# A change to a kernel

A Trainium2 kernel in raw Bass. Each change is traced through the code before it is run; then its result is given, and at the end why.

## The inputs

From the reference program:

~~~python
kernel_name = 'mk_seq_postln_d2_jaxref_r8_a2d4ea'
~~~

The reference program's inputs, by name, type and shape:

~~~text
L0_attn_x: float32 [8, 256, 256]
L0_attn_W_in: float32 [1024, 256]
L0_attn_conv_w: float32 [512, 1, 4]
L0_attn_conv_b: float32 [512]
L0_attn_W_out: float32 [256, 512]
L0_attn_W_mlp1: float32 [1024, 256]
L0_attn_W_mlp2: float32 [256, 1024]
L0_ffn_gate_w: float32 [32, 256]
L0_ffn_Wg: float32 [32, 256, 96]
L0_ffn_Wu: float32 [32, 256, 96]
L0_ffn_Wd: float32 [32, 96, 256]
L0_ffn_cWg: float32 [16, 256, 128]
L0_ffn_cWu: float32 [16, 256, 128]
L0_ffn_cWd: float32 [16, 128, 256]
L1_attn_Wq: float32 [256, 2048]
L1_attn_bq: float32 [2048]
L1_attn_Wk: float32 [256, 512]
L1_attn_bk: float32 [512]
L1_attn_Wv: float32 [256, 512]
L1_attn_bv: float32 [512]
L1_attn_Wo: float32 [2048, 256]
L1_attn_bo: float32 [256]
L1_ffn_gate_weight: float32 [16, 256]
L1_ffn_gate_up_weights: float32 [16, 352, 256]
L1_ffn_down_weights: float32 [16, 256, 176]
L1_ffn_shared_gate_up: float32 [704, 256]
L1_ffn_shared_down: float32 [256, 352]
~~~

## The kernel

This version passes the check below. Parts that the changes do not touch are left out, as marked.

~~~python
from contextlib import ExitStack
import numpy as np
import concourse.bass as bass
from concourse import mybir
ALU = mybir.AluOpType
ACT = mybir.ActivationFunctionType
AX_X = mybir.AxisListType.X
F32 = mybir.dt.float32
F32R = mybir.dt.float32r
BF16 = mybir.dt.bfloat16
U32 = mybir.dt.uint32
U16 = mybir.dt.uint16
P = 128
D = 256
DC = D // P
N_TOK = 8 * 256
SEQ = 256
BLK = 512
N_BLK = N_TOK // BLK
BPH = 2
N_HALF = N_BLK // BPH
TT = BLK // P
D_IN = 512
CT = D_IN // P
TAPS = 4
D_MLP = 4 * D
MT = D_MLP // P
# ... lines 28 to 34 left out
NE = 32
SMALL = 0.05
HEADS, DH, KV = 16, 128, 4
GRP = HEADS // KV
VP = 4
SCALE = float(1.0 / np.sqrt(np.float32(DH)))
# ... lines 41 to 43 left out
def build_program(nc, xT, w_mix, conv_wb, gw0, gw1, moe_w, sel, w_att, att_b, ident_d, outT):
    with ExitStack() as keep:
# ... lines 46 to 48 left out
        def sem(name):
            return keep.enter_context(nc.semaphore(name))
        xh = sb("xh", [P, DC, N_TOK], F32R)
        xl = sb("xl", [P, DC, N_TOK], F32R)
# ... lines 53 to 55 left out
        mean_w = sb("mean_w", [P, P])
        half_c = sb("half_c", [P, 1])
        one_c = sb("one_c", [P, 1])
        iota_f = sb("iota_f", [P, NE])
        ln_r = [sb(f"ln_r{i}", [P, DC, BLK]) for i in range(2)]
# ... lines 61 to 64 left out
        convw = sb("convw", [P, CT, TAPS + 1])
        attb = sb("attb", [P, HEADS + KV + KV + DC])
        gwr = sb("gwr", [P, 2, DC, NE])
        gwh = sb("gwh", [P, 2, DC, NE], F32R)
        gwl = sb("gwl", [P, 2, DC, NE], F32R)
# ... lines 70 to 84 left out
        W_MIX = DC * 2 * D_IN + CT * D + DC * D_MLP + MT * D
# ... lines 86 to 88 left out
        with ExitStack() as phase:
            stack.append(phase)
            mixh = sb("mixh", [P, W_MIX], F32R)
            mixl = sb("mixl", [P, W_MIX], F32R)
# ... lines 93 to 98 left out
        with ExitStack() as tables:
# ... lines 100 to 103 left out
            with ExitStack() as phase:
                stack.append(phase)
                xp = [sb(f"xp{i}", [P, 2, SEQ + TAPS - 1]) for i in range(2)]
                cacc = [sb(f"cacc{i}", [P, 2, SEQ]) for i in range(2)]
                sxc = sb("sxc", [P, BLK])
                sz = [sb(f"sz{i}", [P, BLK]) for i in range(2)]
# ... lines 110 to 149 left out
        ps = keep.enter_context(nc.psum_tensor("ps", [P, 8, BLK], F32))
        STAT = 7
        def f32(ap):
            return ap.bitcast(F32)
# ... lines 154 to 164 stand in the diff
        n_sum = sem("n_sum")
        n_stat = sem("n_stat")
        n_in = sem("n_in")
        n_pow = sem("n_pow")
# ... lines 169 to 176 left out
        l_xh = sem("l_xh")
        l_xl = sem("l_xl")
        pad_zero = sem("pad_zero")
        xp_mm = sem("xp_mm")
# ... lines 181 to 186 stand in the diff
        y_hi = sem("y_hi")
        y_lo = sem("y_lo")
        mix_out = sem("mix_out")
        x1_done = sem("x1_done")
# ... lines 191 to 245 left out
        R1, R2, LN = "first", "second", "layer"
        LAST = N_BLK - 1
        order = [(R1, 0), (R1, 1)]
        for b in range(N_BLK):
            order += [(LN, b - 1)] * (b >= 1) + [(R2, b)] * (b < LAST) + [(R1, b + 2)] * (b + 2 < N_BLK) + [(R2, LAST)] * (b == LAST - 1)
        order += [(LN, k) for k in range(N_BLK - 1, 4 * N_BLK)]
        rank = {norm: n for n, norm in enumerate(order)}
        r_rank = {norm: n for n, norm in enumerate(x for x in order if x[0] != LN)}
        LN_OFF = rank[(LN, N_BLK)] - N_BLK
        def ln_rank(k):
            return rank[(LN, k)] if isinstance(k, int) else k + LN_OFF
        def r_of(k):
            if not isinstance(k, int):
# ... lines 259 to 268 stand in the diff
        def att_norms(b):
            if isinstance(b, int) and b == 0:
                k = 2 * N_BLK - 2
                return {3: k, 8: k + 1}, {4: k, 11: k + 1}, {7: k, 12: k + 1}
# ... lines 273 to 278 left out
        RAWW = 1024
        N_RAW_A = W_MIX // RAWW
# ... lines 281 to 322 left out
        def first_tile(phase_d, half):
            return (N_HALF * TILES_0 + half * TILES_1) if phase_d else half * TILES_0
        block = keep.enter_context(nc.Block())
        @block.sync
# ... lines 327 to 333 stand in the diff
            x_load(a_x, 0, ax_in)
            mix_load(0)
            mix_load(1)
            sp.dma_start(ident[:], ident_d).then_inc(const_in, 16)
            sp.dma_start(convw[:], conv_wb).then_inc(const_in, 16)
            sp.dma_start(attb[:], att_b).then_inc(const_in, 16)
            sp.dma_start(gwr[:, 0], gw0).then_inc(const_in, 16)
            sp.dma_start(gwr[:, 1], gw1).then_inc(const_in, 16)
            mix_load(2)
            x_load(a_xr, 0, axr_in)
            sp.wait_ge(n_x, rank[(R1, 0)] + 1)
# ... lines 345 to 347 left out
            for b in range(1, N_BLK):
                if b + 1 < N_BLK:
                    sp.wait_ge(n_x, rank[(R1, b)] + 1)
                    x_load(a_x, b + 1, ax_in)
                if b < LAST:
                    sp.wait_ge(l_r, b)
                    x_load(a_xr, b, axr_in)
            def att_load(c):
                if not isinstance(c, int):
                    sp.wait_ge(att_lo, c)
                sp.dma_start(raw[:], w_att[:, bass.ds(c * RAWW, RAWW)]).then_inc(att_in, 16)
            def tile_loads(g, t, s, first=False):
                if not first:
                    sp.wait_ge(w_lo, g - 1)
                sp.dma_start(wraw[s][:], moe_w[t]).then_inc(w_in[s], 16)
                if not first:
                    sp.wait_ge(e_c, BPH * (g - 1))
                sp.dma_start(selt[s][:].bitcast(U16), sel[t]).then_inc(sel_in[s], 16)
            sp.wait_ge(mix_out, N_BLK)
            for half in range(N_HALF):
# ... lines 368 to 377 left out
                sp.wait_ge(e_g, 1)
# ... lines 379 to 387 left out
            sp.wait_ge(e_dn, BPH * N_HALF * TILES_0)
            for b in range(N_BLK):
                if b:
                    sp.wait_ge(v_mm, b * VP)
                sp.wait_ge(l_xl, N_BLK + b + 1)
                sp.dma_start(f32(xbh[:]), f32(xh[:, :, b * BLK:(b + 1) * BLK])).then_inc(xb_in, 16)
                sp.dma_start(f32(xbl[:]), f32(xl[:, :, b * BLK:(b + 1) * BLK])).then_inc(xb_in, 16)
            sp.wait_ge(v_mm, N_BLK * VP)
            sp.wait_ge(s_mm, N_BLK * HEADS)
# ... lines 397 to 404 left out
            for b in range(N_BLK):
                sp.wait_ge(n_x, ln_rank(3 * N_BLK + b) + 1)
                sp.dma_start(outT[:, :, b * BLK:(b + 1) * BLK], r_of(3 * N_BLK + b)[:]).then_inc(store, 16)
            sp.wait_ge(store, 16 * N_BLK)
        @block.gpsimd
        def _(pool):
            def norm_sum(n):
                pool.wait_ge(n_sq, n + 1)
                nc.gpsimd.tensor_tensor(n_sumb[:], n_sqb[:, 0], n_sqb[:, 1], ALU.add).then_inc(n_sum, 1)
            def norm_pow(n):
                pool.wait_ge(n_in, n + 1)
                nc.gpsimd.tensor_tensor(n_powb[:], n_inb[:], half_c[:].broadcast_to([P, TT]), ALU.pow).then_inc(n_pow, 1)
            def norm(n):
                norm_sum(n)
                norm_pow(n)
            def ln_sum(k):
                pool.wait_ge(l_r, k + 1)
                pool.wait_ge(n_stat, ln_rank(k))
                nc.gpsimd.tensor_tensor(n_sumb[:], r_of(k)[:, 0], r_of(k)[:, 1], ALU.add).then_inc(l_sum, 1)
            def ln(k):
                ln_sum(k)
                norm(ln_rank(k))
            def y_low(b, ct):
                pool.wait_ge(y_hi, b * CT + ct + 1)
# ... lines 429 to 439 stand in the diff
                nc.gpsimd.tensor_tensor(res(b)[:], res(b)[:], a_x1[:], ALU.add).then_inc(x01_done, 1)
                norm_pow(rank[(R2, b)])
            for b in range(LAST):
# ... lines 443 to 452 stand in the diff
                return nc.gpsimd.tensor_tensor(out, x, one_c[:].broadcast_to(list(x.shape)), ALU.mult)
            def tile_split(g, s, first=False):
                pool.wait_ge(w_in[s], 8 * (g - s) + 16)
                if not first:
# ... lines 457 to 459 left out
                nc.gpsimd.tensor_tensor(wl[s][:], wraw[s][:], f32(wh[s][:]), ALU.subtract).then_inc(w_lo, 1)
            def att_split(c):
                pool.wait_ge(att_in, 16 * c + 16)
                at = bass.ds(c * RAWW, RAWW)
                pool_round(atth[:, at], raw[:]).then_inc(att_hi, 1)
                pool.wait_ge(att_hi, c + 1)
                nc.gpsimd.tensor_tensor(attl[:, at], raw[:], f32(atth[:, at]), ALU.subtract).then_inc(att_lo, 1)
# ... lines 467 to 505 left out
        def _(act):
            def mix_split_hi(c):
                act.wait_ge(mix_in[c % 2], 16 * (c // 2 + 1))
                nc.scalar.copy(mixh[:, c * RAWW:(c + 1) * RAWW], ln_r[c % 2][:].rearrange("p a b -> p (a b)")).then_inc(mix_hi, 1)
# ... lines 510 to 513 left out
            def rms_hi(i, b):
                act.wait_ge(n_x, rank[(i, b)] + 1)
                if i == R1 and b >= 1:
                    act.wait_ge(z_mm, b * CT)
                if i == R2 and b == LAST:
                    act.wait_ge(z_mm, N_BLK * CT)
                elif i == R2 and b >= 1:
                    act.wait_ge(m1_mm, b * MT)
                nc.scalar.copy((hh[0] if i == R1 else h_of(b)[0])[:], n_sqb[:]).then_inc(r_hh, 1)
            def rms_sq(i, b):
                if i == R1:
                    act.wait_ge(ax_in, 16 * (b + 1))
                else:
                    act.wait_ge(x1_done, b + 1)
                n = rank[(i, b)]
                if n:
                    act.wait_ge(r_hl, r_rank[(i, b)])
                norm_sq(n, a_x if i == R1 else a_x1)
            def ln_sq(k):
                act.wait_ge(l_xc, k + 1)
                norm_sq(ln_rank(k), r_of(k))
            def ln_hi(k, b):
                act.wait_ge(n_x, ln_rank(k) + 1)
# ... lines 537 to 548 stand in the diff
                if b >= 1:
                    act.wait_ge(mix_out, b)
                nc.scalar.copy(yh[:, ct], yt[:]).then_inc(y_hi, 1)
            def relu(b, j):
                act.wait_ge(m1_mm, b * MT + j + 1)
                if b or j >= NR:
                    act.wait_ge(m2_mm, b * MT + j - NR + 1)
                nc.scalar.activation(rh[:, j % NR], ps[:, 4 + j % 3], ACT.Relu).then_inc(m1_hi, 1)
            def routing_out(u, i):
                ne = E0 if u < N_HALF else E1
                act.wait_ge(g_mm, u * BPH + i + 1)
                nc.scalar.copy(lgt[0:ne, i], ps[0:ne, STAT]).then_inc(g_lt, 1)
            def routing_act(u):
                act.wait_ge(g_dif, u + 1)
# ... lines 563 to 570 stand in the diff
            nc.scalar.copy(ident_r[:], ident[:]).then_inc(const_ready, 1)
            nc.scalar.copy(ident_b[:], ident[:]).then_inc(const_ready, 1)
            rms_hi(R1, 0)
            for b in range(-1, N_BLK - 1):
                if b >= 1:
                    ln_sq(b - 1)
                if b >= 0:
                    rms_sq(R2, b)
                if b < 0:
                    mix_split_hi(2)
                    rms_sq(R1, 1)
                xp_out(b + 1, 0)
                z_out(b + 1, 0)
# ... lines 584 to 587 left out
                xp_out(b + 1, 1)
                xc_act(b + 1, 0)
                z_out(b + 1, 1)
                y_high(b + 1, 0)
                if b >= 0:
# ... lines 593 to 632 stand in the diff
                    ln_sq(LAST - 1)
                if j == 6:
                    ln_hi(LAST - 1, LAST - 1)
            def step_silu(n, q):
                act.wait_ge(e_g, n + 1)
                nc.scalar.activation(sg[q][:], ps[:, 4], ACT.Silu).then_inc(e_sg, 1)
            def step_hi(n, q):
                act.wait_ge(e_t2, n + 1)
                nc.scalar.copy(ah[q][:], t2[q][:]).then_inc(e_ah, 1)
# ... lines 642 to 647 left out
            def sums_out(k0, done):
                act.wait_ge(e_dn, done)
                for q in range(BPH):
                    nc.scalar.copy(r_of(k0 + q)[:], ps[:, 2 * q:2 * q + 2]).then_inc(l_r, 1)
# ... lines 652 to 689 left out
            def head_q(b, h):
                act.wait_ge(q_mm, b * HEADS + h + 1)
                nc.scalar.activation(qh[h % 2][:], ps[:, q_bank(b, h)], ACT.Identity, bias=attb[:, h:h + 1]).then_inc(q_hi, 1)
            def head_exp(b, h):
                act.wait_ge(s_neg, b * HEADS + h + 1)
                for t in range(TT):
                    nc.scalar.activation(pr[h % 2][:, t], ps[:, 2 + t // 2, (t % 2) * SEQ:(t % 2 + 1) * SEQ], ACT.Exp,
                                         bias=smx[h % 2][:, t:t + 1], scale=SCALE,
                                         accum_out=ssum[h % 2][:, t:t + 1]).then_inc(s_exp, 1)
            def head_t(b, h):
                act.wait_ge(t_mm, b * HEADS + h + 1)
                nc.scalar.copy(pth[:], ps[:, 4:6].rearrange("p a (k q) -> p a k q", k=2)).then_inc(t_hi, 1)
            def head_o(b, h):
                act.wait_ge(o_mm, b * HEADS + h + 1)
                nc.scalar.activation(oh[:], ps[:, 7], ACT.Identity, bias=attb[:, HEADS + KV + h // GRP:HEADS + KV + h // GRP + 1]).then_inc(o_hi, 1)
            def kv_k(b, k):
                act.wait_ge(k_mm, b * KV + k + 1)
                nc.scalar.activation(kh[k % 2][:], ps[:, 6], ACT.Identity, bias=attb[:, HEADS + k:HEADS + k + 1]).then_inc(k_hi, 1)
            def value(b, g, h):
                act.wait_ge(v_mm, b * VP + g + 1)
                nc.scalar.copy(v_part(vh, g), ps[:, v_bank(b, g)].rearrange("p (t d) -> p t d", t=2)).then_inc(v_hi, 1)
            def att_sums(b):
                act.wait_ge(y_mm, b * HEADS + HEADS)
                for m in range(DC):
                    ins = nc.scalar.activation(ln_r[0][:, m], ps[:, m], ACT.Identity, bias=attb[:, HEADS + 2 * KV + m:HEADS + 2 * KV + m + 1])
                ins.then_inc(l_r, 1)
            def attention(b, first=False, last=False):
# ... lines 717 to 724 left out
                def taken(h):
                    if last and h < BPH:
                        routing_out(2, h)
# ... lines 728 to 731 left out
            attention(N_BLK - 1, last=True)
            for half in range(N_HALF):
                experts(True, half)
            for k in range(4 * N_BLK - BPH, 4 * N_BLK):
# ... lines 736 to 747 stand in the diff
                dve.wait_ge(mix_hi, c + 1)
                o = c * RAWW
                nc.vector.tensor_tensor(mixl[:, o:o + RAWW], ln_r[c % 2][:].rearrange("p a b -> p (a b)"),
                                        f32(mixh[:, o:o + RAWW]), ALU.subtract).then_inc(mix_lo, 1)
            def norm_floor(n, layer):
                dve.wait_ge(n_stat, n + 1)
                if layer:
                    nc.vector.tensor_scalar(n_inb[:], ps[:, STAT, 0:TT], EPS, None, ALU.add).then_inc(n_in, 1)
                else:
                    nc.vector.tensor_scalar(n_inb[:], ps[:, STAT, 0:TT], TINY, None, ALU.max).then_inc(n_in, 1)
            def stat_bc():
                return ps[:, STAT:STAT + 1].broadcast_to([P, DC, BLK])
            def rms_mul(i, b):
                dve.wait_ge(n_bc, rank[(i, b)] + 1)
                x = a_x if i == R1 else a_x1
                nc.vector.tensor_tensor(n_sqb[:], x[:], stat_bc(), ALU.mult).then_inc(n_x, 1)
            def rms_lo(i, b):
                dve.wait_ge(r_hh, r_rank[(i, b)] + 1)
                high, low = (hh[0], hl[0]) if i == R1 else h_of(b)
                nc.vector.tensor_tensor(low[:], n_sqb[:], f32(high[:]), ALU.subtract).then_inc(r_hl, 1)
            def ln_center(k):
                dve.wait_ge(l_mean, k + 1)
                nc.vector.tensor_tensor(r_of(k)[:], r_of(k)[:], stat_bc(), ALU.subtract).then_inc(l_xc, 1)
            def ln_mul(k):
                dve.wait_ge(n_bc, ln_rank(k) + 1)
                nc.vector.tensor_tensor(r_of(k)[:], r_of(k)[:], stat_bc(), ALU.mult).then_inc(n_x, 1)
            def ln_lo(k, b):
                dve.wait_ge(l_xh, k + 1)
# ... lines 776 to 788 stand in the diff
                dve.wait_ge(xc_silu, b * CT + ct + 1)
                if b or ct:
                    dve.wait_ge(y_lo, b * CT + ct)
                nc.vector.tensor_tensor(yt[:], sxc[:], sz[ct % 2][:], ALU.mult).then_inc(y_prod, 1)
            def relu_lo(b, j):
                dve.wait_ge(m1_hi, b * MT + j + 1)
                nc.vector.scalar_tensor_tensor(out=rl[:, j % NR], in0=ps[:, 4 + j % 3], scalar=0.0, in1=f32(rh[:, j % NR]),
                                               op0=ALU.max, op1=ALU.subtract).then_inc(m1_lo, 1)
            def advance(table, n=1000):
                for _ in range(n):
                    if next(table, None) is None:
                        return
# ... lines 801 to 803 left out
            def routing_dve(u):
                def link(ins):
                    chain[0] += 1
                    ins.then_inc(g_dve, 1)
# ... lines 808 to 821 left out
                nc.vector.tensor_tensor(ex[:], lg[:], bc(lmx[:]), ALU.subtract).then_inc(g_dif, 1)
# ... lines 823 to 842 left out
                for t in range(HT):
                    ins = nc.vector.max(top[:, t], sc[:, t, 0:ne])
# ... lines 845 to 849 left out
                for t in range(HT):
                    ins = nc.vector.max_index(tix[:, t], top[:, t], sc[:, t, 0:ne])
# ... lines 852 to 859 left out
                for k in range(TOP_K):
                    dst = msk if k == 0 else eqk
# ... lines 862 to 888 left out
                for i, c in enumerate((cw, cws) if layer == 0 else (cw,)):
                    for part in range(3):
                        if part < 2:
# ... lines 892 to 894 left out
                            link(nc.vector.tensor_tensor(c[:], c[:], cpart[i][:, :, part], ALU.subtract))
# ... lines 896 to 898 left out
                            nc.vector.tensor_copy(cpart[i][:, :, part], c[:]).then_inc(g_part, 1)
                            yield 1
            def routing_table(u, i):
# ... lines 902 to 914 stand in the diff
                dve.wait_ge(x01_done, b + 1)
                nc.vector.tensor_tensor(r_of(b)[:], ps[:, 2:4], res(b)[:], ALU.add).then_inc(l_r, 1)
            def mixer_sum(b):
                dve.wait_ge(mix_out, b + 1)
                if b < LAST:
                    dve.wait_ge(axr_in, 16 * (b + 1))
                nc.vector.tensor_tensor(a_x1[:], ps[:, 0:2], res(b)[:], ALU.add).then_inc(x1_done, 1)
            for b in range(-1, LAST):
# ... lines 923 to 925 left out
                if b >= 0:
                    mixer_sum(b)
                if b >= 1:
                    norm_floor(ln_rank(b - 1), True)
                conv(b + 1, 0)
                if b >= 1:
                    ln_mul(b - 1)
                if b >= 0:
# ... lines 934 to 988 stand in the diff
                if j == 1:
                    ln_center(LAST - 1)
                if j == 3:
                    norm_floor(ln_rank(LAST - 1), True)
                if j == 5:
                    ln_mul(LAST - 1)
                if j == 6:
                    ln_lo(LAST - 1, LAST - 1)
                advance(table, 5 if j < 5 else 3)
            mlp_sum(LAST)
            advance(table)
            for i in range(2):
                routing_table(0, i)
            def tile_dve(g, between=None, i0=0):
                for q in range(BPH):
# ... lines 1004 to 1006 left out
                    nc.vector.tensor_tensor(t1[:], ps[:, 5], sg[q][:], ALU.mult).then_inc(e_t1, 1)
                    dve.wait_ge(e_t1, n + 1)
                    dve.wait_ge(e_c, n + 1)
                    nc.vector.tensor_tensor(t2[q][:], ps[:, 6], t1[:], ALU.mult).then_inc(e_t2, 1)
                    dve.wait_ge(e_ah, n + 1)
                    nc.vector.tensor_tensor(al[q][:], t2[q][:], f32(ah[q][:]), ALU.subtract).then_inc(e_al, 1)
                    if between:
                        between(i0 + q)
            def experts(phase_d, half):
# ... lines 1016 to 1036 left out
                table = routing_dve(2 * phase_d + 1) if half == 0 else None
# ... lines 1038 to 1059 left out
            def head_q(b, h):
                dve.wait_ge(q_hi, b * HEADS + h + 1)
                nc.vector.scalar_tensor_tensor(out=ql[h % 2][:], in0=ps[:, q_bank(b, h)], scalar=attb[:, h:h + 1], in1=f32(qh[h % 2][:]),
                                               op0=ALU.add, op1=ALU.subtract).then_inc(q_lo, 1)
            def head_max(b, h):
# ... lines 1065 to 1067 left out
                nc.vector.tensor_scalar(smx[h % 2][:], smx[h % 2][:], -SCALE, None, ALU.mult).then_inc(s_neg, 1)
            def head_norm(b, h):
# ... lines 1070 to 1072 left out
                nc.vector.tensor_tensor(pr[h % 2][:], pr[h % 2][:], ssum[h % 2][:, :, None].broadcast_to([P, TT, SEQ]), ALU.mult).then_inc(s_prob, 1)
            def head_t(b, h):
                dve.wait_ge(t_hi, b * HEADS + h + 1)
                nc.vector.tensor_tensor(ptl[:].rearrange("p a k q -> p a (k q)"), ps[:, 4:6], f32(pth[:]).rearrange("p a k q -> p a (k q)"), ALU.subtract).then_inc(t_lo, 1)
            def head_o(b, h):
                dve.wait_ge(o_hi, b * HEADS + h + 1)
                nc.vector.scalar_tensor_tensor(out=ol[:], in0=ps[:, 7], scalar=attb[:, HEADS + KV + h // GRP:HEADS + KV + h // GRP + 1], in1=f32(oh[:]),
                                               op0=ALU.add, op1=ALU.subtract).then_inc(o_lo, 1)
            def kv_k(b, k):
                dve.wait_ge(k_hi, b * KV + k + 1)
                nc.vector.scalar_tensor_tensor(out=kl[k % 2][:], in0=ps[:, 6], scalar=attb[:, HEADS + k:HEADS + k + 1], in1=f32(kh[k % 2][:]),
                                               op0=ALU.add, op1=ALU.subtract).then_inc(k_lo, 1)
            def value(b, g, h):
                dve.wait_ge(v_hi, b * VP + g + 1)
                nc.vector.tensor_tensor(v_part(vl, g), ps[:, v_bank(b, g)].rearrange("p (t d) -> p t d", t=2),
                                        f32(v_part(vh, g)), ALU.subtract).then_inc(v_lo, 1)
            def attention(b, first=False, last=False):
                mean, var, factor = att_norms(b)
                table = routing_dve(2) if last else None
# ... lines 1092 to 1119 left out
        def _(pe):
            def norm_stat(n):
                pe.wait_ge(n_sum, n + 1)
                if not isinstance(n, int) or n:
                    pe.wait_ge(n_x, n)
                for t in range(TT):
                    mm = nc.tensor.matmul(ps[:, STAT, t:t + 1], n_sumb[:, t * P:(t + 1) * P], mean_w[:, 0:1], start=True, stop=True,
                                          skip_group_check=True)
                mm.then_inc(n_stat, 1)
# ... lines 1129 to 1132 left out
                                          start=True, stop=True, skip_group_check=True)
                mm.then_inc(n_bc, 1)
            def ln_mean(k):
                pe.wait_ge(l_sum, k + 1)
# ... lines 1137 to 1147 stand in the diff
                product(ps[:, bank], [(w_in_t(c, kind * CT + ct), (hh[0][:, c], hl[0][:, c])) for c in range(DC)])\
                    .then_inc(z_mm if kind else xp_mm, 1)
            def mix_product(b, ct):
# ... lines 1151 to 1156 stand in the diff
                    mm.then_inc(mix_out, 1)
            def mlp_up(b, j):
# ... lines 1159 to 1168 stand in the diff
                if b and j == 0:
                    pe.wait_ge(l_r, b)
                for m in range(DC):
                    mm = product(ps[:, 2 + m], [(w_m2_t(j, m), (rh[:, j % NR], rl[:, j % NR]))], first=j == 0, last=j == MT - 1)
                mm.then_inc(m2_mm, 1)
            def routing_logits(u, i):
                layer, half = divmod(u, N_HALF)
                ne = E0 if layer == 0 else E1
                pe.wait_ge(gwl_ready, 1)
                pe.wait_ge(l_xl, 2 * layer * N_BLK + half * BPH + i + 1)
# ... lines 1179 to 1183 left out
                product(ps[0:ne, STAT], [((gwh[:, layer, c, 0:ne], gwl[:, layer, c, 0:ne]),
                                          (xh[:, c, b * BLK:(b + 1) * BLK], xl[:, c, b * BLK:(b + 1) * BLK])) for c in range(DC)])\
                    .then_inc(g_mm, 1)
            def routing_columns(u):
                ne = E0 if u < N_HALF else E1
                pe.wait_ge(g_lt, (u + 1) * BPH)
# ... lines 1190 to 1204 stand in the diff
                        ln_mean(b - 1)
                    mix_product(b, 2)
                    mix_product(b, 3)
                    pe.wait_ge(r_hl, r_rank[(R1, b + 1)] + 1)
                project(b + 1, 0, 0)
                if b >= 1:
                    norm_stat(ln_rank(b - 1))
                project(b + 1, 0, 1)
                if b >= 1:
                    norm_bc(ln_rank(b - 1))
                project(b + 1, 1, 0)
                n = rank[(R2, b)] if b >= 0 else rank[(R1, 1)]
# ... lines 1217 to 1228 stand in the diff
                            mlp_up(b, j)
# ... lines 1230 to 1235 stand in the diff
                                norm_bc(rank[(R1, b + 2)])
                        else:
                            if j < BPH:
                                routing_logits(0, j)
                            if j == 2:
                                routing_columns(0)
                            if j in (2, 3):
                                for ct in range(2):
                                    mix_product(LAST, 2 * (j - 2) + ct)
# ... lines 1245 to 1249 left out
            pe.wait_ge(r_hl, r_rank[(R2, LAST)] + 1)
# ... lines 1251 to 1280 left out
            def tile_pe(g, s, half, table, first=False, before=None, after=None, i0=0):
                pe.wait_ge(w_lo, g + 1)
                for q in range(BPH):
# ... lines 1284 to 1300 left out
                    nc.tensor.matmul(ps[:, 6], selt[s][:], cwt[table][:, half, q * BLK:(q + 1) * BLK], start=True, stop=True).then_inc(e_c, 1)
# ... lines 1302 to 1352 left out
            def kv_k(b, k):
                if k or not isinstance(b, int) or b:
                    pe.wait_ge(q_lo, b * HEADS + k * GRP)
                product(ps[:, 6], [(w_k_t(c, k), (xh[:, c, cols(b)], xl[:, c, cols(b)])) for c in range(DC)]).then_inc(k_mm, 1)
# ... lines 1357 to 1550 left out
    for w, which in ((gate, 0), (up, 1), (down, 2)):
# ... lines 1552 to 1572 left out
def kernel(**inputs):
# ... lines 1574 to 1610 left out
    ins = [nc.dram_tensor(f"in_{k}", v.shape, mybir.dt.from_np(v.dtype), kind="ExternalInput").ap() for k, v in arrays.items()]
    out = nc.dram_tensor("out_t", (P, DC, N_TOK), F32, kind="ExternalOutput").ap()
    by = dict(zip(arrays, ins))
# ... lines 1614 to 1618 left out
~~~

## The check

Each version is built for the chip and then run in the instruction-level simulator with its race detector on. The run must end, and the outputs must be finite and agree with the reference within bounds. A version can fail by a data race, a semaphore race, a deadlock, NaN or inf, wrong values, a read of memory that it has not written, or a refusal by the build. The simulator fills memory that was never written with NaN and refuses most reads of bytes that still belong to an earlier tile.

## Change 1, to the kernel above

~~~diff
--- before.py
+++ after.py
@@ -154,11 +154,13 @@
         def cols(b):
             return bass.ds(b * BLK, BLK)
         const_in = sem("const_in")
+        const_set = sem("const_set")
         const_ready = sem("const_ready")
         gwl_ready = sem("gwl_ready")
         mix_in = [sem("mix_in0"), sem("mix_in1")]
         mix_hi = sem("mix_hi")
         mix_lo = sem("mix_lo")
+        mix_lo_g = sem("mix_lo_g")
         ax_in = sem("ax_in")
         axr_in = sem("axr_in")
         n_sq = sem("n_sq")
@@ -181,6 +183,7 @@
         z_mm = sem("z_mm")
         xp_ev = sem("xp_ev")
         z_ev = sem("z_ev")
+        conv_0 = sem("conv_0")
         conv_tap = sem("conv_tap")
         xc_silu = sem("xc_silu")
         y_prod = sem("y_prod")
@@ -259,10 +262,19 @@
                 return ln_r[0]
             return ln_r[{2 * N_BLK - 2: 1, 2 * N_BLK - 1: 0}.get(k, 0 if 2 * N_BLK <= k < 3 * N_BLK else k % 2)]
         ROUTE_AFTER = {0: rank[(R2, LAST - 1)] + 1, 1: ln_rank(N_BLK - 1) + 1, 2: ln_rank(3 * N_BLK - 3) + 1, 3: ln_rank(3 * N_BLK - 1) + 1}
+        def xp_bank(b, ct):
+            return 0 if 1 <= b < LAST and ct >= 2 else 4 + ct % 2
+        def z_bank(b, ct):
+            return 1 if 1 <= b < LAST and ct >= 2 else 6
         def res(b):
             return a_x if b == LAST else a_xr
         def h_of(b):
             return (hh[0], hl[0]) if b == LAST else (hh[1], hl[1])
+        MIX_V = 3
+        def mix_split_done(eng, n):
+            eng.wait_ge(mix_lo, min(n, MIX_V))
+            if n > MIX_V:
+                eng.wait_ge(mix_lo_g, n - MIX_V)
         def due_norms(phase_d, half):
             k0 = (3 if phase_d else 1) * N_BLK
             return [k0, k0 + 1] if half else [k0 - 1]
@@ -327,7 +339,7 @@
         def _(sp):
             def mix_load(c):
                 if c >= 2:
-                    sp.wait_ge(mix_lo, c - 1)
+                    mix_split_done(sp, c - 1)
                 sp.dma_start(ln_r[c % 2][:].rearrange("p a b -> p (a b)"), w_mix[:, c * RAWW:(c + 1) * RAWW]).then_inc(mix_in[c % 2], 16)
             def x_load(dst, b, done):
                 sp.dma_start(dst[:], xT[:, :, b * BLK:(b + 1) * BLK]).then_inc(done, 16)
@@ -429,11 +441,26 @@
                 if b >= 1:
                     pool.wait_ge(mix_out, b)
                 nc.gpsimd.tensor_tensor(yl[:, ct], yt[:], f32(yh[:, ct]), ALU.subtract).then_inc(y_lo, 1)
-            pool.wait_ge(const_ready, 7)
-            norm(rank[(R1, 0)])
+            def mix_split_lo(c):
+                pool.wait_ge(mix_hi, c + 1)
+                o = c * RAWW
+                nc.gpsimd.tensor_tensor(mixl[:, o:o + RAWW], ln_r[c % 2][:].rearrange("p a b -> p (a b)"),
+                                        f32(mixh[:, o:o + RAWW]), ALU.subtract).then_inc(mix_lo_g, 1)
+            def ln_lo(k):
+                pool.wait_ge(l_xh, k + 1)
+                nc.gpsimd.tensor_tensor(xl[:, :, k * BLK:(k + 1) * BLK], r_of(k)[:], f32(xh[:, :, k * BLK:(k + 1) * BLK]),
+                                        ALU.subtract).then_inc(l_xl, 1)
+            norm_sum(rank[(R1, 0)])
+            pool.wait_ge(const_set, 4)
+            norm_pow(rank[(R1, 0)])
             norm(rank[(R1, 1)])
-            for ct in range(CT):
+            mix_split_lo(3)
+            y_low(0, 0)
+            mix_split_lo(4)
+            for ct in range(1, CT):
                 y_low(0, ct)
+            mix_split_lo(5)
+            mix_split_lo(6)
             def second(b):
                 pool.wait_ge(x1_done, b + 1)
                 norm_sum(rank[(R2, b)])
@@ -443,10 +470,16 @@
                 if b >= 1:
                     ln(b - 1)
                 second(b)
-                for ct in range(CT):
-                    y_low(b + 1, ct)
+                if b >= 1:
+                    ln_lo(b - 1)
+                y_low(b + 1, 0)
+                y_low(b + 1, 1)
                 if b + 2 < N_BLK:
-                    norm(rank[(R1, b + 2)])
+                    norm_sum(rank[(R1, b + 2)])
+                y_low(b + 1, 2)
+                if b + 2 < N_BLK:
+                    norm_pow(rank[(R1, b + 2)])
+                y_low(b + 1, 3)
             second(LAST)
             ln(LAST - 1)
             def pool_round(out, x):
@@ -537,12 +570,14 @@
                 nc.scalar.copy(xh[:, :, cols(b)], r_of(k)[:]).then_inc(l_xh, 1)
             def xp_out(b, ct):
                 act.wait_ge(xp_mm, b * CT + ct + 1)
-                nc.scalar.copy(xp[ct % 2][:, :, TAPS - 1:], ps[:, 4 + ct % 2].rearrange("p (a t) -> p a t", a=2)).then_inc(xp_ev, 1)
+                bank = ps[:, xp_bank(b, ct)].rearrange("p (a t) -> p a t", a=2)
+                nc.scalar.copy(xp[ct % 2][:, :, TAPS - 1:], bank).then_inc(xp_ev, 1)
+                nc.scalar.activation(cacc[ct % 2][:], bank, ACT.Identity, bias=convw[:, ct, TAPS:], scale=convw[:, ct, TAPS - 1:TAPS]).then_inc(conv_0, 1)
             def z_out(b, ct):
                 act.wait_ge(z_mm, b * CT + ct + 1)
-                nc.scalar.activation(sz[ct % 2][:], ps[:, 6], ACT.Silu).then_inc(z_ev, 1)
+                nc.scalar.activation(sz[ct % 2][:], ps[:, z_bank(b, ct)], ACT.Silu).then_inc(z_ev, 1)
             def xc_act(b, ct):
-                act.wait_ge(conv_tap, (b * CT + ct + 1) * TAPS)
+                act.wait_ge(conv_tap, (b * CT + ct + 1) * (TAPS - 1))
                 nc.scalar.activation(sxc[:], cacc[ct % 2][:].rearrange("p a t -> p (a t)"), ACT.Silu).then_inc(xc_silu, 1)
             def y_high(b, ct):
                 act.wait_ge(y_prod, b * CT + ct + 1)
@@ -563,8 +598,8 @@
                 nc.scalar.activation(ex[:], ex[:], ACT.Exp).then_inc(g_exp, 1)
                 if u < N_HALF:
                     nc.scalar.activation(sc[:], lg[:], ACT.Exp, scale=-1.0).then_inc(g_exp, 1)
+            rms_sq(R1, 0)
             mix_split_hi(0)
-            rms_sq(R1, 0)
             mix_split_hi(1)
             act.wait_ge(const_in, 5 * 16)
             nc.scalar.copy(gwh[:], gwr[:]).then_inc(const_ready, 1)
@@ -593,40 +628,56 @@
                     rms_hi(R2, b)
                 if b < 0:
                     mix_split_hi(4)
-                xp_out(b + 1, 2)
-                xc_act(b + 1, 1)
-                z_out(b + 1, 2)
-                y_high(b + 1, 1)
-                xp_out(b + 1, 3)
-                xc_act(b + 1, 2)
-                z_out(b + 1, 3)
-                y_high(b + 1, 2)
+                if b in (-1, LAST - 1):
+                    xp_out(b + 1, 2)
+                    xc_act(b + 1, 1)
+                    z_out(b + 1, 2)
+                    y_high(b + 1, 1)
+                    xp_out(b + 1, 3)
+                    xc_act(b + 1, 2)
+                    z_out(b + 1, 3)
+                    y_high(b + 1, 2)
                 if b < 0:
                     rms_hi(R1, 1)
                     xc_act(0, 3)
                     y_high(0, 3)
                     mix_split_hi(5)
                     mix_split_hi(6)
+                elif b < LAST - 1:
+                    for j in range(MT):
+                        relu(b, j)
+                        if j == 0:
+                            xc_act(b + 1, 1)
+                            y_high(b + 1, 1)
+                        if j == 1:
+                            xp_out(b + 1, 2)
+                            z_out(b + 1, 2)
+                            rms_sq(R1, b + 2)
+                        if j == 2:
+                            xc_act(b + 1, 2)
+                            y_high(b + 1, 2)
+                        if j == 4:
+                            xp_out(b + 1, 3)
+                            z_out(b + 1, 3)
+                        if j == 5:
+                            rms_hi(R1, b + 2)
+                            xc_act(b + 1, 3)
+                        if j == 6:
+                            y_high(b + 1, 3)
                 else:
                     for j in range(MT):
                         relu(b, j)
                         if j == 0:
                             xc_act(b + 1, 3)
                             y_high(b + 1, 3)
-                        if b + 2 < N_BLK:
-                            if j == 1:
-                                rms_sq(R1, b + 2)
-                            if j == 5:
-                                rms_hi(R1, b + 2)
-                        else:
-                            if j < BPH:
-                                routing_out(0, j)
-                            if j == 4:
-                                rms_sq(R2, LAST)
-                            if j == 5:
-                                routing_act(0)
-                            if j == 7:
-                                rms_hi(R2, LAST)
+                        if j < BPH:
+                            routing_out(0, j)
+                        if j == 4:
+                            rms_sq(R2, LAST)
+                        if j == 5:
+                            routing_act(0)
+                        if j == 7:
+                            rms_hi(R2, LAST)
             for j in range(MT):
                 relu(LAST, j)
                 if j == 2:
@@ -736,12 +787,12 @@
                 ln_sq(k)
         @block.vector
         def _(dve):
-            nc.vector.memset(mean_w[:], 1.0 / D).then_inc(const_ready, 1)
-            nc.vector.memset(half_c[:], -0.5).then_inc(const_ready, 1)
-            nc.vector.memset(one_c[:], 1.0).then_inc(const_ready, 1)
+            nc.vector.memset(mean_w[:], 1.0 / D).then_inc(const_set, 1)
+            nc.vector.memset(half_c[:], -0.5).then_inc(const_set, 1)
+            nc.vector.memset(one_c[:], 1.0).then_inc(const_set, 1)
             for e in range(NE):
                 ins = nc.vector.memset(iota_f[:, e:e + 1], float(e))
-            ins.then_inc(const_ready, 1)
+            ins.then_inc(const_set, 1)
             for i in range(2):
                 nc.vector.memset(xp[i][:, :, 0:TAPS - 1], 0.0).then_inc(pad_zero, 1)
             def mix_split_lo(c):
@@ -776,13 +827,12 @@
                 nc.vector.tensor_tensor(xl[:, :, cols(b)], r_of(k)[:], f32(xh[:, :, cols(b)]), ALU.subtract).then_inc(l_xl, 1)
             def conv(b, ct):
                 src, dst = xp[ct % 2], cacc[ct % 2]
-                dve.wait_ge(xp_ev, b * CT + ct + 1)
-                n = (b * CT + ct) * TAPS
-                nc.vector.tensor_scalar(dst[:], src[:, :, TAPS - 1:], convw[:, ct, TAPS - 1:TAPS], convw[:, ct, TAPS:],
-                                        ALU.mult, ALU.add).then_inc(conv_tap, 1)
-                for k in range(1, TAPS):
-                    w = TAPS - 1 - k
-                    dve.wait_ge(conv_tap, n + k)
+                dve.wait_ge(conv_0, b * CT + ct + 1)
+                n = (b * CT + ct) * (TAPS - 1)
+                for k in range(TAPS - 1):
+                    w = TAPS - 2 - k
+                    if k:
+                        dve.wait_ge(conv_tap, n + k)
                     nc.vector.scalar_tensor_tensor(out=dst[:], in0=src[:, :, w:w + SEQ], scalar=convw[:, ct, w:w + 1],
                                                    in1=dst[:], op0=ALU.mult, op1=ALU.add).then_inc(conv_tap, 1)
             def prod(b, ct):
@@ -902,13 +952,13 @@
                 dve.wait_ge(g_tr, tr_count(u, i) + 1)
                 nc.vector.tensor_copy(cwt[i][:, u % N_HALF], ps[0:3 * NE, STAT].bitcast(BF16)).then_inc(g_cwt, 1)
             mix_split_lo(0)
+            mix_split_lo(1)
             norm_floor(rank[(R1, 0)], False)
             rms_mul(R1, 0)
-            mix_split_lo(1)
-            dve.wait_ge(const_ready, 7)
-            nc.vector.tensor_tensor(gwl[:], gwr[:], f32(gwh[:]), ALU.subtract).then_inc(gwl_ready, 1)
             rms_lo(R1, 0)
             mix_split_lo(2)
+            dve.wait_ge(const_ready, 3)
+            nc.vector.tensor_tensor(gwl[:], gwr[:], f32(gwh[:]), ALU.subtract).then_inc(gwl_ready, 1)
             dve.wait_ge(pad_zero, 2)
             def mlp_sum(b):
                 dve.wait_ge(m2_mm, (b + 1) * MT)
@@ -934,55 +984,58 @@
                     norm_floor(rank[(R2, b)], False)
                 if b < 0:
                     norm_floor(rank[(R1, 1)], False)
-                    mix_split_lo(3)
                 conv(b + 1, 1)
                 if b >= 0:
                     rms_mul(R2, b)
                 else:
                     rms_mul(R1, 1)
                 prod(b + 1, 0)
-                if b >= 1:
-                    ln_lo(b - 1, b - 1)
                 if b >= 0:
                     rms_lo(R2, b)
-                if b < 0:
-                    mix_split_lo(4)
-                conv(b + 1, 2)
-                prod(b + 1, 1)
-                conv(b + 1, 3)
-                prod(b + 1, 2)
+                if b in (-1, LAST - 1):
+                    conv(b + 1, 2)
+                    prod(b + 1, 1)
+                    conv(b + 1, 3)
+                    prod(b + 1, 2)
                 if b < 0:
                     rms_lo(R1, 1)
                     prod(0, 3)
-                    mix_split_lo(5)
-                    mix_split_lo(6)
+                elif b < LAST - 1:
+                    for j in range(MT):
+                        relu_lo(b, j)
+                        if j == 0:
+                            prod(b + 1, 1)
+                        if j == 1:
+                            conv(b + 1, 2)
+                        if j == 2:
+                            prod(b + 1, 2)
+                        if j == 3:
+                            norm_floor(rank[(R1, b + 2)], False)
+                        if j == 4:
+                            conv(b + 1, 3)
+                        if j == 5:
+                            rms_mul(R1, b + 2)
+                        if j == 6:
+                            rms_lo(R1, b + 2)
+                            prod(b + 1, 3)
                 else:
-                    if b == LAST - 1:
-                        table = routing_dve(0)
+                    table = routing_dve(0)
                     for j in range(MT):
                         relu_lo(b, j)
                         if j == 0:
                             prod(b + 1, 3)
-                        if b + 2 < N_BLK:
-                            if j == 3:
-                                norm_floor(rank[(R1, b + 2)], False)
-                            if j == 5:
-                                rms_mul(R1, b + 2)
-                            if j == 6:
-                                rms_lo(R1, b + 2)
-                        else:
-                            if j == 2:
-                                advance(table, 1)
-                            if j == 3:
-                                mixer_sum(LAST)
-                            if j == 4:
-                                advance(table, 2)
-                            if j == 5:
-                                norm_floor(rank[(R2, LAST)], False)
-                            if j == 6:
-                                rms_mul(R2, LAST)
-                            if j == 7:
-                                rms_lo(R2, LAST)
+                        if j == 2:
+                            advance(table, 1)
+                        if j == 3:
+                            mixer_sum(LAST)
+                        if j == 4:
+                            advance(table, 2)
+                        if j == 5:
+                            norm_floor(rank[(R2, LAST)], False)
+                        if j == 6:
+                            rms_mul(R2, LAST)
+                        if j == 7:
+                            rms_lo(R2, LAST)
             mlp_sum(LAST - 1)
             for j in range(MT):
                 relu_lo(LAST, j)
@@ -1137,11 +1190,16 @@
                 pe.wait_ge(n_x, ln_rank(k))
                 nc.tensor.matmul(ps[:, STAT], mean_w[:], n_sumb[:], start=True, stop=True).then_inc(l_mean, 1)
             def project(b, ct, kind):
-                bank = (4 + ct % 2) if kind == 0 else 6
+                bank = z_bank(b, ct) if kind else xp_bank(b, ct)
                 n = b * CT + ct
-                if kind == 0 and n >= 2:
-                    pe.wait_ge(xp_ev, n - 1)
-                if kind == 1 and n >= 1:
+                beside = 1 <= b < LAST
+                if beside and ct == 2:
+                    pe.wait_ge(x1_done, b)
+                elif kind == 0 and beside and ct == 3:
+                    pe.wait_ge(conv_0, n)
+                elif kind == 0 and n >= 2:
+                    pe.wait_ge(conv_0, n - 1)
+                elif kind == 1 and n >= 1:
                     pe.wait_ge(z_ev, n)
                 if ct == 0 and b >= 2:
                     pe.wait_ge(m1_lo, (b - 1) * MT)
@@ -1151,6 +1209,9 @@
                 pe.wait_ge(y_lo, b * CT + ct + 1)
                 if b and ct == 0:
                     pe.wait_ge(x1_done, b)
+                    if b < LAST:
+                        pe.wait_ge(conv_0, (b + 1) * CT)
+                        pe.wait_ge(z_ev, (b + 1) * CT)
                 for m in range(DC):
                     mm = product(ps[:, m], [(w_out_t(ct, m), (yh[:, ct], yl[:, ct]))], first=ct == 0, last=ct == CT - 1)
                 if ct == CT - 1:
@@ -1159,10 +1220,11 @@
                 n = b * MT + j
                 if n >= 3:
                     pe.wait_ge(m1_lo, n - 2 if j >= 3 else b * MT)
+                so_far = (b + 1) * CT + (2 if b + 1 < LAST else CT)
                 if j < 2 and b + 1 < N_BLK:
-                    pe.wait_ge(xp_ev, (b + 2) * CT - 1 + j)
+                    pe.wait_ge(conv_0, so_far - 1 + j)
                 if j == 2 and b + 1 < N_BLK:
-                    pe.wait_ge(z_ev, (b + 2) * CT)
+                    pe.wait_ge(z_ev, (b + 1) * CT + (2 if b + 1 < LAST else CT))
                 product(ps[:, 4 + j % 3], [(w_m1_t(c, j), (h_of(b)[0][:, c], h_of(b)[1][:, c])) for c in range(DC)]).then_inc(m1_mm, 1)
             def mlp_down(b, j):
                 pe.wait_ge(m1_lo, b * MT + j + 1)
@@ -1190,15 +1252,16 @@
                 for t in range(HT):
                     mm = nc.tensor.transpose(ps[:, STAT, t * ne:(t + 1) * ne], lgt[0:ne, t // TT, (t % TT) * P:(t % TT + 1) * P], ident[0:ne, 0:ne])
                 mm.then_inc(g_col, 1)
-            pe.wait_ge(const_ready, 7)
+            pe.wait_ge(const_set, 4)
             norm_stat(rank[(R1, 0)])
+            pe.wait_ge(const_ready, 3)
             norm_bc(rank[(R1, 0)])
-            pe.wait_ge(mix_lo, 2)
+            mix_split_done(pe, 2)
             pe.wait_ge(r_hl, 1)
             for b in range(-1, LAST):
                 if b >= 0:
                     if b == 0:
-                        pe.wait_ge(mix_lo, 3)
+                        mix_split_done(pe, 3)
                     mix_product(b, 0)
                     mix_product(b, 1)
                     if b >= 1:
@@ -1217,12 +1280,13 @@
                 norm_stat(n)
                 project(b + 1, 1, 1)
                 norm_bc(n)
-                for ct in range(2, CT):
-                    project(b + 1, ct, 0)
-                    project(b + 1, ct, 1)
+                if b in (-1, LAST - 1):
+                    for ct in range(2, CT):
+                        project(b + 1, ct, 0)
+                        project(b + 1, ct, 1)
                 if b >= 0:
                     if b == 0:
-                        pe.wait_ge(mix_lo, N_RAW_A)
+                        mix_split_done(pe, N_RAW_A)
                     pe.wait_ge(r_hl, r_rank[(R2, b)] + 1)
                     for j in range(MT + 2):
                         if j < MT:
@@ -1230,6 +1294,9 @@
                         if j >= 2:
                             mlp_down(b, j - 2)
                         if b + 2 < N_BLK:
+                            if j in (0, 3):
+                                for kind in range(2):
+                                    project(b + 1, 2 if j == 0 else 3, kind)
                             if j == 3:
                                 norm_stat(rank[(R1, b + 2)])
                             if j == 5:
~~~

### Trace

1. Hunks in order.
- New semaphores `const_set`, `mix_lo_g`, `conv_0`.
- `xp_bank`/`z_bank` use banks 0/1 for blocks 1 and 2 at ct 2, 3; `mix_split_done` with `MIX_V = 3`.
- SP `mix_load` waits through the helper.
- Pool takes raw chunks 3..6 and `ln_lo` for k = 0, 1. Its startup is reordered, and `norm_sum`/`norm_pow` are split around `y_low`.
- ACT `xp_out` also writes `cacc` (last tap plus bias). `xc_act` counts 3 taps. `rms_sq(R1, 0)` comes first, and ct 2, 3 of blocks 1, 2 move into the MLP loop.
- DVE memsets count on `const_set`, `conv` has 3 steps, chunks 3..6 and two `ln_lo` are gone, and its schedule mirrors ACT.
- PE gets new waits in `project`, `mix_product` and `mlp_up`, and projections of ct 2, 3 at j = 0, 3.

2. Constants. `const_ready` was 4 memsets + 3 ACT copies = 7; the waits are now 4 and 3. `norm_stat` reads `mean_w` after `const_set` 4, `norm_bc` follows `const_ready` 3, and Pool reads `half_c` after `const_set` 4. Does DVE later read `iota_f` with no wait on its memset? `norm_floor` waits `n_stat` 1, which PE raises after its `const_set` 4 wait, so the order is there. ACT's new read of `convw` follows `act.wait_ge(const_in, 5 * 16)`. DVE reads `convw` after `const_ready` 3, behind that same ACT wait.

3. Raw chunks. W_MIX = 2048+1024+2048+2048 = 7168, so 7 chunks. DVE does 0, 1, 2 (`mix_lo` 3) and Pool does 3..6 (`mix_lo_g` 4). `mix_load(2)` waits `mix_lo` 1; `mix_load(5)` waits `mix_lo` 3 and `mix_lo_g` 1, so chunk 3 is out of `ln_r[1]`; `mix_load(6)` waits `mix_lo_g` 2, so chunk 4 is out of `ln_r[0]`. PE needs chunks 0-1 for `project`, 2 for `mix_product`, all for the MLP: helper values 2, 3, 7. `mlp_sum(0)` overwrites `ln_r[0]` after `m2_mm` 8, which lies behind the wait for 7. The loads of chunks 3..6 are in left-out lines.

4. Can startup lock? SP's chunk 2 needs only DVE chunk 0. DVE's chunk 1 needs ACT hi(1), which waits only on a load. PE's `norm_bc` needs five constant loads, issued before `mix_load(2)`. Pool `norm(rank[(R1, 1)])` needs `n_in` 2, from DVE after `conv(0,0)`, which needs `conv_0` 1 from ACT after `project(0,0,0)`, which needs `r_hl` 1 and `mix_lo` 2. DVE issues both without Pool's later work. Pool chunk 4 precedes `y_low(0,1)`: ACT hi(4) comes before `y_high(0,1)`, and load 4 needs `mix_lo` 3, already issued by DVE. No cycle.

5. Convolution. ACT writes scale·x + bias with tap 3; DVE adds w = 2, 1, 0 at k = 0, 1, 2. Counts: n = 0 gives 3 and n = 15 gives 48, matching `xc_act`. DVE waits only `conv_0`, not `xp_ev`. The `xp` copy stands just before in ACT's queue, which the Trainium skill calls strict FIFO, and the increment sits on the later activation; `att_sums` likewise increments only on its last instruction. PSUM input and [P,1] scale and bias are legal for ACT.

6. Overwrites by ACT. `xp_out(n)` writes `xp[n%2]` and `cacc[n%2]`; DVE's conv(n-2) and ACT's own `xc_act(n-2)` must both be over, which ACT knows once it has passed `y_high(n-2)`'s wait on `y_prod`, ahead of `xp_out(n)`. Block 1: `xp_out(1,2)` at j=1 follows `xc_act(1,0)`; `xp_out(1,3)` at j=4 follows `xc_act(1,1)` at j=0; `xp_out(2,0)` follows `xc_act(1,2)`; `xp_out(2,1)` follows `xc_act(1,3)` at j=5. Each `xc_act` waits on all the taps. `sxc`: `xc_act(1,1)` follows `y_high(1,0)`, (1,2) follows `y_high(1,1)`, (1,3) follows `y_high(1,2)`, and each `y_high` waits on the `prod` that reads it. `sz`: `z_out(1,3)` at j=4 follows `y_high(1,1)`. These close.

7. Banks 0 and 1. `project(1,2,·)` waits `x1_done` 1, so `mixer_sum(0)` has read them. `project(1,3,0)` waits `conv_0` 7 (item 6 read); `project(1,3,1)` waits `z_ev` 7. `mix_product(1,0)` waits `x1_done` 1, `conv_0` 8, `z_ev` 8; block 2 needs 12 and 12. Block 3 uses banks 4, 5, 6, so `mix_product(3,0)` needs only `x1_done` 3. `mlp_down` stays in banks 2 and 3, so no accumulation group is cleared.

8. Banks 4 to 6. `mlp_up` with b=0: `so_far` = 6; j=0 waits `conv_0` 5, j=1 waits 6, j=2 waits `z_ev` 6. These are block 1's ct 0, 1 readers. b=2: `so_far` = 16, waits 15, 16 and `z_ev` 16. `project(2,0,0)` waits `conv_0` 7 and `m1_lo` 8; bank 4 was last read by the MLP, so the second wait covers it. `project(3,2,0)` waits `conv_0` 13, item 12 in bank 4. All match.

9. Interleaved loop, b = 0, for deadlock. PE j=0: up, then `project(1,2)`. ACT: relu 0, `xc_act(1,1)`, `y_high(1,1)`; DVE: relu_lo 0, `prod(1,1)` with `y_lo` 5 from Pool. ACT j=1: `xp_out(1,2)` needs `xp_mm` 7, issued at PE j=0. DVE j=1 conv needs `conv_0` 7. ACT j=2 `y_high(1,2)` needs DVE j=2, which needs relu 2, earlier on ACT. PE j=3 needs `m1_lo` 2, `conv_0` 7 and `z_ev` 7, then `norm_stat`. Pool `norm_sum(R1,2)` needs ACT j=1's `rms_sq`. Pool `norm_pow` follows `y_low(1,2)`, so needs `y_hi` 7 from ACT j=2, not later. DVE j=5 needs `n_bc`, ACT j=5 needs DVE's `n_x`, DVE j=6 needs `r_hh`, and ACT j=6 needs DVE j=6. All edges go forward. `rms_hi(R1,2)` waits `z_mm` 8, so both late projections have read `hh[0]`. Loop b = 1 repeats with block 2.

10. Pool `ln_lo(k)` reads `ln_r[k%2]`; does DVE's `mlp_sum(k+2)` overwrite it early? That sum waits `x01_done` k+3, raised in `second(k+2)`, which Pool issues an iteration after `ln_lo(k)`. The skill warns that Pool cores drift, but a completion increment needs all eight, and each finishes its own share of the earlier instruction first. ACT's `ln_hi` read is covered as Pool waited `l_xh`. The call of `ln_hi` inside the loop is left out.

11. `l_xl` now has two incrementing engines. Pool gives 1 and 2; DVE's `ln_lo(2)` follows `l_mean`, which follows Pool's `ln_sum(2)`, issued after both Pool increments. PE's waits for 1 and 2 cannot be met by DVE. `mix_lo`, `mix_lo_g`, `conv_0` and `const_set` each have one incrementer.

12. Norm buffers. `norm_sum(R1, b+2)` overwrites `n_sumb` after the previous `norm_pow`, whose `n_in` wait implies PE's stat read. `mixer_sum(b+1)` overwrites `a_x1` only after `mix_out`, behind `y_low(b+1,·)`, which Pool issues after `second(b)`. Both hold.

13. Weighing. No count, bank or overwrite fails in printed lines. The riskiest new access is the projection into banks 0 and 1 between two mixer accumulations; `pe.wait_ge(x1_done, b)` and `pe.wait_ge(conv_0, (b + 1) * CT)` with its `z_ev` twin close it. Residual risk sits in left-out lines, such as another wait on the old `const_ready` total. The forecast is a pass.

Verdict before the run: it passes the check (chance of passing: 87 in 100).

### Result

The version passed the check.

## Why change 1 passed

A near version failed with a semaphore race:

~~~text
SemaphoreRace: Activation (I-900) increments semaphore 101:const_ready from 4 to 5 and is not ordered after PE (I-5410)'s wait for it >= 4, which can be met by DVE (I-2662) (incremented it to 1), DVE (I-2663) (incremented it to 2), DVE (I-2664) (incremented it to 3), DVE (I-2696) (incremented it to 4) and also by DVE (I-2662) (incremented it to 1), DVE (I-2663) (incremented it to 2), DVE (I-2664) (incremented it to 3) and this update: on hardware the wait may pass after either.
~~~

From that version to this one:

~~~diff
--- before.py
+++ after.py
@@ -155,4 +155,5 @@
             return bass.ds(b * BLK, BLK)
         const_in = sem("const_in")
+        const_set = sem("const_set")
         const_ready = sem("const_ready")
         gwl_ready = sem("gwl_ready")
@@ -451,5 +452,5 @@
                                         ALU.subtract).then_inc(l_xl, 1)
             norm_sum(rank[(R1, 0)])
-            pool.wait_ge(const_ready, 4)
+            pool.wait_ge(const_set, 4)
             norm_pow(rank[(R1, 0)])
             norm(rank[(R1, 1)])
@@ -787,10 +788,10 @@
         @block.vector
         def _(dve):
-            nc.vector.memset(mean_w[:], 1.0 / D).then_inc(const_ready, 1)
-            nc.vector.memset(half_c[:], -0.5).then_inc(const_ready, 1)
-            nc.vector.memset(one_c[:], 1.0).then_inc(const_ready, 1)
+            nc.vector.memset(mean_w[:], 1.0 / D).then_inc(const_set, 1)
+            nc.vector.memset(half_c[:], -0.5).then_inc(const_set, 1)
+            nc.vector.memset(one_c[:], 1.0).then_inc(const_set, 1)
             for e in range(NE):
                 ins = nc.vector.memset(iota_f[:, e:e + 1], float(e))
-            ins.then_inc(const_ready, 1)
+            ins.then_inc(const_set, 1)
             for i in range(2):
                 nc.vector.memset(xp[i][:, :, 0:TAPS - 1], 0.0).then_inc(pad_zero, 1)
@@ -957,5 +958,5 @@
             rms_lo(R1, 0)
             mix_split_lo(2)
-            dve.wait_ge(const_ready, 7)
+            dve.wait_ge(const_ready, 3)
             nc.vector.tensor_tensor(gwl[:], gwr[:], f32(gwh[:]), ALU.subtract).then_inc(gwl_ready, 1)
             dve.wait_ge(pad_zero, 2)
@@ -1252,7 +1253,7 @@
                     mm = nc.tensor.transpose(ps[:, STAT, t * ne:(t + 1) * ne], lgt[0:ne, t // TT, (t % TT) * P:(t % TT + 1) * P], ident[0:ne, 0:ne])
                 mm.then_inc(g_col, 1)
-            pe.wait_ge(const_ready, 4)
+            pe.wait_ge(const_set, 4)
             norm_stat(rank[(R1, 0)])
-            pe.wait_ge(const_ready, 7)
+            pe.wait_ge(const_ready, 3)
             norm_bc(rank[(R1, 0)])
             mix_split_done(pe, 2)
~~~

The easiest place to break was the constants handshake. The old code waited only for the full total, `const_ready` 7, which needs all four DVE and all three ACT increments. The change lets PE start `norm_stat`, and Pool `norm_pow`, after the memsets alone.

The near version did that with `pe.wait_ge(const_ready, 4)` and `pool.wait_ge(const_ready, 4)` on the shared semaphore. The message names PE's wait. It can be met by DVE's four increments, or by three of them plus ACT's I-900, because nothing orders that ACT increment after the wait or after DVE's four increments. By the rule in the message, a partial count is a race when an increment ordered after neither the wait nor the increments it counted can help to reach it.

In the passing version the four memset increments go to `const_set`, which only DVE raises, and `pe.wait_ge(const_set, 4)` needs all of them. `const_ready` keeps ACT's three copies, and its printed waits ask for 3, the full total. The near message reports only one fault. Pool's wait in the near version, `pool.wait_ge(const_ready, 4)`, had the same shape and was likely exposed too (the message does not report it).

The bank 0/1 reuse is held by `pe.wait_ge(x1_done, b)` before the projections. Before the next mixer accumulation, `conv_0` and `z_ev` at `(b + 1) * CT` hold it.

On a chip. No chip run of this version is shown, and a pass in the simulator leaves that open.

The trace in hindsight. The forecast was right. Step 2 recounts correctly (4 + 3 = 7, now 4 and 3). Step 11 lists `const_set` among the semaphores with one incrementer, which is enough to rule out this race. Neither step says that a partial wait of 4 on a shared `const_ready` would be a race, so the near version's fault was closed without being named. Steps 7 and 8 decide the bank reuse, and their values (8 and 8, 12 and 12, 5 and 6, 15 and 16) recount. Step 3 leaned on left-out lines for loading chunks 3 to 6, and step 10 for the `ln_hi` call. The pass settles both for the checker, along with step 13's doubt about an unseen wait on the old total.

To carry over. When a wait for a semaphore's full total is replaced by an earlier wait for part of it, check that no other engine's increment can make up that partial count. If one can, give the early group its own semaphore and recount every wait on both.
